# A change to a kernel

A Trainium2 kernel in raw Bass for eight cores. Each change is traced through the code before it is run; then its result is given, and at the end why.

## The inputs

The reference program's inputs, by name, type and shape, before any split over the cores:

~~~text
x: float32 [8, 512, 512]
condB_theta: float32 [8]
condB_phi: float32 [8]
itok_B_34_63: int32 [8]
fside_Bx16xSxS_0: float32 [8, 16, 512, 512]
itok_B_0_15: int32 [8]
condB_dt: float32 [8]
mask_Bx1xSxS_bk0: bool [8, 1, 512, 512]
L1_cond_W_ada: float32 [512, 1024]
L1_cond_b_ada: float32 [1024]
L1_cond_Wq: float32 [512, 512]
L1_cond_bq: float32 [512]
L1_cond_Wk: float32 [512, 512]
L1_cond_bk: float32 [512]
L1_cond_Wv: float32 [512, 512]
L1_cond_bv: float32 [512]
L1_cond_Wo: float32 [512, 512]
L1_cond_bo: float32 [512]
L1_cond_W1: float32 [512, 2048]
L1_cond_b1: float32 [2048]
L1_cond_W2: float32 [2048, 512]
L1_cond_b2: float32 [512]
L1_cond_g2: float32 [512]
L1_cond_beta2: float32 [512]
L2_cond_down_W: float32 [128, 512]
L2_cond_down_b: float32 [128]
L2_cond_up_W: float32 [512, 128]
L2_cond_up_b: float32 [512]
L2_cond_expert_W: float32 [16, 128, 128]
L2_cond_expert_b: float32 [16, 128]
L2_cond_domain_emb: float32 [16, 128]
L2_cond_ln_gamma: float32 [512]
L2_cond_ln_beta: float32 [512]
L3_cond_A_grid: float32 [2, 512, 512]
L3_cond_B_grid: float32 [3, 512, 512]
~~~

## The kernel

This version passes the check below. Parts that the changes do not touch are left out, as marked.

~~~python
import math
from contextlib import ExitStack
import concourse.bass as bass
import concourse.mybir as mybir
from concourse.alu_op_type import AluOpType as ALU
ACT = mybir.ActivationFunctionType
F32 = mybir.dt.float32
F32R = mybir.dt.float32r
BF16 = mybir.dt.bfloat16
I32 = mybir.dt.int32
U8 = mybir.dt.uint8
P = 128
S = 512
D = 512
T = S // P
DT = D // P
HEADS = 16
DH = D // HEADS
GH = P // DH
GROUPS = HEADS // GH
# ... lines 21 to 23 left out
FT = FF // P
QUARTERS = 4
FQ = FT // QUARTERS
# ... lines 27 to 51 left out
EDGE_OWN, EDGE_OTHER = [3.5, -4.5, 2.5, -0.5], [0.5, -1.5, 1.5, -0.5]
LAST = T - 1
W = D + 2
EDGE_ROWS = 2 * LAST
ORDER = (0, LAST, 1, 2)
ENDS = (1, LAST, 2, 0)
JOB_X, JOB_Q0, JOB_K0 = 0, T, T + 1
JOB_V = T + 4
# ... lines 60 to 65 left out
SLOTS = 5
RING = SLOTS * GH
SCORE_BANKS = 3
# ... lines 69 to 73 left out
def slot_project(g, which):
    if g == 1:
        return range(which - 1, which)
    first = g * T * GH - 23 + 7 * which
    return range(first, first + 4)
# ... lines 79 to 81 left out
    if stage == 0:
        return slot_taken(GROUPS - 1, 1) + 1 + (len(OUTPUT_GROUPS[0]) + 1) * j + j // 3
    return (OUTPUT_GROUPS[stage][-1] + 1) * T * GH + 2 + GH * j
# ... lines 85 to 91 stand in the diff
    return JOB_QK + 2 * (g - 2) if g >= 2 else JOB_Q0 + 2 * g
def job_k(g):
    return job_q(g) + 1
def by_rows(array):
    return array.rearrange("(p t) d -> p t d", t=T)
def identity(nc, pool, padded, ident, zeroed):
    nc.gpsimd.memset(padded[:, :], 0.0).then_inc(zeroed, 1)
    pool.wait_ge(zeroed, 1)
    return nc.gpsimd.affine_select(out=ident[:, :], in_=ident[:, :], compare_op=ALU.not_equal, fill=1.0,
# ... lines 101 to 104 left out
class Shared:
    def __init__(self, nc, ctx):
        def sb(name, shape, dt=F32):
            return ctx.enter_context(nc.sbuf_tensor(name, shape, dt))
        def sem(name):
            return ctx.enter_context(nc.semaphore(name))
        self.padded = sb("padded", [P, P + 2 * PAD])
        self.ident = self.padded[:, PAD:PAD + P]
        self.weights = sb("weights", [P, QUARTERS, 2 * DT * D], F32R)
        self.x1 = sb("x1", [P, T, D])
        self.raw = sb("raw", [P, DT, D])
        self.columns = sb("columns", [P, COLUMNS])
        self.ints = self.columns[:, COL_INTS:COL_INTS + 2].bitcast(I32)
        self.scalars = self.columns[:, COL_SCALARS:COL_SCALARS + 3]
# ... lines 119 to 125 left out
        self.banks = [ctx.enter_context(nc.psum_tensor(f"shared{i}", [P, 512], F32)) for i in range(SCORE_BANKS)]
    def slot(self, n, part, tiles=DT):
        size = DT * D
# ... lines 129 to 135 stand in the diff
            return at.enter_context(nc.sbuf_tensor("at_" + name, shape, dt))
        def sem(name):
            return ctx.enter_context(nc.semaphore("at_" + name))
        def bank(name):
            return ctx.enter_context(nc.psum_tensor("at_" + name, [P, 512], F32))
        ident, x1, raw = shared.ident, shared.x1, shared.raw
        stats, moments, rstd = shared.stats, shared.moments, shared.rstd
        wv, wq, wk, xt = ([shared.slot(n, part) for part in range(2)] for n in (SLOT_V, SLOT_QW, SLOT_KW, SLOT_X))
# ... lines 144 to 152 stand in the diff
        with ExitStack() as late:
            sb("under_h", [P, 2 * DT * S], at=late)
        stacks = [[sb(f"{n}_stack{i}", [KR, GH, S], F32R) for n in "qk"] for i in range(2)]
        q_stack, k_stack = [s[0] for s in stacks], [s[1] for s in stacks]
        rows = sb("rows", [P, 4, D])
        bv, bo, g2, beta2 = (rows[:, n, :] for n in (ROW_BV, ROW_BO, ROW_G2, ROW_BETA2))
        wo = sb("wo", [P, DT, D])
        masked_add, ident_bf = sb("masked_add", [P, T, S], BF16), sb("ident_bf", [P, P], BF16)
        bq = sb("bq", [P, GROUPS])
        cond_cols = sb("cond_cols", [P, 2 * DT])
        angle, turns, waves = (sb(n, [P, 2, 4]) for n in ("angle", "turns", "waves"))
        unused = sb("unused", [P, 1])
        step_x, silu = sb("step_x", [P, 2]), sb("silu", [P, DT])
        v_sb = sb("v_sb", [P, T, D])
        later_q, later_k = ([sb(f"{n}_{part}", [P, S], F32R)[:, :] for part in ("hi", "lo")] for n in "qk")
        with ExitStack() as early:
            first_q, first_k = ([sb(f"first_{n}_{part}", [P, S], F32R, at=early)[:, :] for part in ("hi", "lo")] for n in "qk")
        ctx_t = sb("ctx_t", [P, GROUPS, S])
# ... lines 171 to 174 left out
        probs = sb("probs", [P, RING, S])
# ... lines 176 to 182 left out
        ps_s = shared.banks
        ps_p = [bank(f"ps_p{i}") for i in range(2)]
        ps_x = [bank(f"ps_x{i}") for i in range(2)]
# ... lines 186 to 192 stand in the diff
        raw_in = [sem(f"raw_in{i}") for i in range(3)]
# ... lines 194 to 200 stand in the diff
        unshifted_made, values_rounded = sem("unshifted_made"), sem("values_rounded")
        mask_made, bias_masked = sem("mask_made"), sem("bias_masked")
        rounded, weights_rounded = sem("rounded"), sem("weights_rounded")
        queries_split, keys_split, values_split = sem("queries_split"), sem("keys_split"), sem("values_split")
        stacked = [[sem(f"{n}_stacked{i}") for n in "qk"] for i in range(2)]
        job_filled, job_taken = sem("job_filled"), sem("job_taken")
# ... lines 207 to 209 left out
        recip_made, recip_ready, recip_spread, recip_copied = sem("recip_made"), sem("recip_ready"), sem("recip_spread"), sem("recip_copied")
        ctx_ready, ctx_taken = sem("ctx_ready"), sem("ctx_taken")
        hid_scaled, divisor_made, hid_taken = sem("hid_scaled"), sem("divisor_made"), sem("hid_taken")
# ... lines 213 to 224 stand in the diff
            engine.dma_start(probs[:, slot * GH:(slot + 1) * GH, :],
                             bias_tiles[g * GH:(g + 1) * GH, t].rearrange("h p k -> p h k")).then_inc(bias_landed[slot], 16)
        def bias_seen(engine, s):
            engine.wait_ge(bias_landed[s % SLOTS], 16 * (s // SLOTS + 1))
        def job_bank(n):
            if n < JOB_Q0:
                return (ps_m, ps_s[2], ps_s[1], ps_s[0])[n]
            if n >= JOB_O[0]:
                return (ps_m, ps_p[0], ps_m, ps_p[1], ps_x[0], ps_p[0], ps_m, ps_x[1])[n - JOB_O[0]]
            if n in (JOB_K0 + 1, JOB_K0 + 2):
                return ps_x[JOB_K0 + 2 - n]
            if n >= JOB_QK or n % 2 == 0:
                return ps_m
            return ps_x[1] if n > JOB_K0 else ps_x[0]
        def in_shape(bank, out):
            return bank[:, :] if len(out.shape) == 2 else bank[:, :].rearrange("p (t n) -> p t n", t=T)
# ... lines 241 to 247 left out
        def stack(engine, g, which, heads):
            parts, out, order = ((q_parts(g), q_stack, (0, 0, 1)), (k_parts(g), k_stack, (0, 1, 0)))[which]
            job = (job_q, job_k)[which](g)
            engine.wait_ge(job_taken, job + 1)
            if g >= 2:
                engine.wait_ge(scores_ready, (g - 1) * T * GH)
            for head in heads:
                for row, part in enumerate(order):
                    engine.dma_start(out[g % 2][row * DH:(row + 1) * DH, head, :].bitcast(F32),
                                     parts[part][head * DH:(head + 1) * DH, :].bitcast(F32)).then_inc(stacked[g % 2][which], 16)
        with nc.Block() as block:
            @block.sync
            def _(sp):
                sp.dma_start(shared.columns[:, :], a["columns"]).then_inc(trig_in, 16)
                sp.dma_start(ada_row[:, :], a["L1_cond_b_ada"].rearrange("(o n) -> o n", o=1)).then_inc(row_in, 16)
                for i in range(2):
                    sp.dma_start(x1[:, i * HX:(i + 1) * HX, :], by_rows(a["x"])[:, i * HX:(i + 1) * HX, :]).then_inc(x_in[i], 16)
                for i in range(DT):
                    sp.dma_start(w_ada[:, i, :], a["L1_cond_W_ada"][i * P:(i + 1) * P]).then_inc(ada_in[i], 16)
# ... lines 267 to 272 left out
                def load_w1(q):
                    if q:
                        sp.wait_ge(shared.w1_split, DT * q)
                    sp.dma_start(raw[:, :, :], a["L1_cond_W1"][:, q * D:(q + 1) * D].rearrange("(t p) n -> p t n", p=P)).then_inc(shared.w1_in, 16)
                for s in range(STEPS):
                    if s < SLOTS:
                        load_bias(sp, s)
                    else:
                        sp.wait_ge(probs_turned, GH * (s - SLOTS) + GH)
                    if s == 0:
                        sp.dma_start(rows[:, ROW_BV:ROW_BO + 1, :], a["attention_rows"][ROW_BV:ROW_BO + 1].partition_broadcast(P)).then_inc(rows_in, 16)
# ... lines 284 to 292 stand in the diff
                sp.wait_ge(shared.w1_split, DT * QUARTERS)
                sp.dma_start(raw[:, :, :], a["L1_cond_W2"][0:D].rearrange("(t p) n -> p t n", p=P)).then_inc(shared.w2_in[0], 16)
            @block.gpsimd
            def _(pool):
                g_ = nc.gpsimd
                identity(nc, pool, shared.padded, ident, zeroed).then_inc(shared.ident_made, 1)
                g_.memset(shared.power[:, :], -0.5).then_inc(shared.ident_made, 1)
                g_.memset(shared.eps[:, :], EPS).then_inc(shared.ident_made, 1)
                def inverse_deviation(n):
                    t = n % T
                    pool.wait_ge(stats_made, 2 * n + 2)
                    g_.tensor_tensor(rstd[:, t:t + 1], moments[:, t, 1:2], shared.eps[:, :], ALU.add).then_inc(rstd_chain, 1)
                    pool.wait_ge(rstd_chain, n + 1)
                    g_.tensor_tensor(rstd[:, t:t + 1], rstd[:, t:t + 1], shared.power[:, :], ALU.pow).then_inc(rstd_made, 1)
                def masked(u):
# ... lines 308 to 310 left out
                    g_.tensor_tensor(tile, tile, masked_add[:, s % T, :], ALU.add).then_inc(bias_masked, 1)
# ... lines 312 to 319 left out
                for t in range(T):
                    pool.wait_ge(residual_scaled, t + 1)
                    g_.tensor_tensor(x1[:, t, :], x1[:, t, :], bo, ALU.add).then_inc(residual_made, 1)
# ... lines 323 to 331 left out
            def _(dve):
# ... lines 333 to 338 left out
                v.memset(ones[:, :], 1.0).then_inc(ones_made, 1)
# ... lines 340 to 342 left out
                for c in range(2):
                    v.tensor_scalar(angle[:, c, 0:HT], shared.columns[:, COL_FREQ:COL_FREQ + HT], step_x[:, 1:2], None,
                                    ALU.mult).then_inc(chain, 1)
# ... lines 346 to 348 left out
                for c in range(2):
                    then(v.tensor_scalar(turns[:, c, :], angle[:, c, :], 1 / (2 * math.pi), 0.25 * c, ALU.mult, ALU.add))
                then(v.tensor_scalar(turns[:, :, :], turns[:, :, :], ROUND, None, ALU.add))
                then(v.tensor_scalar(turns[:, :, :], turns[:, :, :], ROUND, None, ALU.subtract))
                for part in (TWO_PI_A, TWO_PI_B, TWO_PI_C):
                    then(v.scalar_tensor_tensor(angle[:, :, :], turns[:, :, :], -part, angle[:, :, :], ALU.mult, ALU.add))
                then(v.tensor_scalar(angle[:, 1, :], angle[:, 1, :], math.pi / 2, None, ALU.add))
                v.tensor_scalar(angle[:, :, :], angle[:, :, :], PI_IN, -PI_IN, ALU.min, ALU.max).then_inc(waved, 1)
                then(v.tensor_scalar(bq[:, :], bq_raw, DH ** -0.5, None, ALU.mult))
                dve.wait_ge(row_in, 16)
                v.tensor_scalar(ada_row[:, 0:D], ada_row[:, 0:D], 1.0, None, ALU.add).then_inc(ones_made, 1)
                dve.wait_ge(shared.ident_made, 3)
                v.tensor_copy(ident_bf[:, :], ident[:, :]).then_inc(consts, 1)
# ... lines 362 to 368 stand in the diff
                        v.scalar_tensor_tensor(second, second, cos, rot[:, 1, c, half, :], ALU.mult, ALU.subtract).then_inc(rotated, 1)
                def take_stats(i):
                    for t in range(i * HX, (i + 1) * HX):
                        dve.wait_ge(rotated, 4 * i + 4)
                        v.bn_stats(stats[:, t, :], x1[:, t, :]).then_inc(stats_made, 1)
                        dve.wait_ge(stats_made, 2 * t + 1)
                        v.bn_aggr(moments[:, t, :], stats[:, t, :]).then_inc(stats_made, 1)
                def standardise(i):
                    for t in range(i * HX, (i + 1) * HX):
                        dve.wait_ge(rstd_made, t + 1)
                        v.tensor_scalar(x1[:, t, :], x1[:, t, :], moments[:, t, 0:1], rstd[:, t:t + 1],
                                        ALU.subtract, ALU.mult).then_inc(x_ready, 1)
                rotate(0)
                take_stats(0)
                rotate(1)
# ... lines 384 to 396 stand in the diff
                    if bias is None:
                        v.tensor_tensor(lo, source, hi.bitcast(F32), ALU.subtract).then_inc(hid_taken if job in JOB_H else job_taken, 1)
                    else:
                        v.scalar_tensor_tensor(lo, source, bias, hi.bitcast(F32), ALU.add, ALU.subtract).then_inc(job_taken, 1)
                def rest_q(g):
                    take_rest(job_q(g), T + 2 * g + 1, q_parts(g)[1], q_parts(g)[0], bq[:, g:g + 1])
                def rest_k(g):
# ... lines 404 to 409 stand in the diff
                                           xt[0][:, t, :].bitcast(F32), ALU.mult, ALU.subtract).then_inc(unshifted_made, 1)
                    dve.wait_ge(unshifted_made, t + 1)
                    v.tensor_scalar(xt[1][:, t, :], unshifted[:, t, :], cond_cols[:, DT + t:DT + t + 1], None, ALU.add).then_inc(job_taken, 1)
                dve.wait_ge(weights_rounded, QUERIES_ROUNDED)
# ... lines 414 to 421 stand in the diff
                    if t == 0:
                        dve.wait_ge(rows_in, 16)
                    dve.wait_ge(job_filled, JOB_V + t + 1)
                    v.tensor_tensor(v_sb[:, t, :], job_bank(JOB_V + t)[:, :], bv, ALU.add).then_inc(job_taken, 1)
                def bias_and_max(u):
                    s, head = u // GH, u % GH
                    dve.wait_ge(scores_ready, u + 1)
                    if u in ON_POOL:
                        dve.wait_ge(bias_masked, ON_POOL.index(u) + 1)
# ... lines 431 to 433 left out
                    v.tensor_tensor_reduce(tile, ps_s[u % SCORE_BANKS][:, :], tile, -1.0, 3.0e38, ALU.add, ALU.min,
# ... lines 435 to 442 left out
                def spoil(s):
                    dve.wait_ge(scores_biased, GH * (s + 1))
                    v.tensor_scalar(spoilt[s % 2][:, :], neg_max[s % 2][:, :], 1.0e10, 0.0, ALU.mult, ALU.mult).then_inc(recip_made, 1)
# ... lines 446 to 450 left out
                def join_spoilt(s):
                    dve.wait_ge(recip_made, 2 * s + 2)
                    v.tensor_tensor(recip[s % 2][:, :], recip[s % 2][:, :], spoilt[s % 2][:, :], ALU.add).then_inc(recip_ready, 1)
                def take_ctx(s):
                    g, t = s // T, s % T
                    dve.wait_ge(recip_copied, s + 1)
                    v.tensor_tensor(ctx_t[:, g, t * P:(t + 1) * P], ps_ctx[s % 2], recip_b[s % 2][:, :],
                                    ALU.mult).then_inc(ctx_taken, 1)
                def round_w1(q, t):
                    if t == 0:
                        last = (JOB_V + T - 1, job_q(GROUPS - 1), job_k(GROUPS - 1), job_k(GROUPS - 1))[q]
                        dve.wait_ge(job_filled, last + 1)
                        dve.wait_ge(shared.w1_in, 16 * q + 16)
                    v.tensor_copy(shared.slot(q, 0)[:, t, :], raw[:, t, :]).then_inc(shared.w1_rounded, 1)
                def new_x1_a(stage, j):
# ... lines 466 to 468 left out
                    else:
                        dve.wait_ge(job_taken, n - T + 1)
                    dve.wait_ge(job_filled, n + 1)
                    v.tensor_tensor(x1[:, j, :], job_bank(n)[:, :], x1[:, j, :], ALU.add).then_inc(job_taken, 1)
                def new_x1(j):
                    dve.wait_ge(job_taken, JOB_OA + T * (EARLY_STAGES - 1) + j + 1)
                    dve.wait_ge(job_filled, JOB_O[j] + 1)
                    v.tensor_tensor(x1[:, j, :], job_bank(JOB_O[j])[:, :], x1[:, j, :], ALU.add).then_inc(job_taken, 1)
                    dve.wait_ge(job_taken, JOB_O[j] + 1)
                    v.bn_stats(stats[:, j, :], x1[:, j, :]).then_inc(stats_made, 1)
                    dve.wait_ge(stats_made, 2 * (T + j) + 1)
                    v.bn_aggr(moments[:, j, :], stats[:, j, :]).then_inc(stats_made, 1)
                def scale_normal(j):
# ... lines 482 to 485 left out
                    v.scalar_tensor_tensor(normed[j], x1[:, j, :], moments[:, j, 0:1], g2,
                                           ALU.subtract, ALU.mult).then_inc(hid_scaled, 1)
                def rest_h(j):
                    take_rest(JOB_H[j], T + 2 * GROUPS + j + 1, columns_of(h[1], j), columns_of(h[0], j))
                last_steps = UNITS + TAKE + 2
# ... lines 491 to 498 stand in the diff
                    if t % GH == 0 and 1 <= step <= STEPS:
                        join_spoilt(step - 1)
# ... lines 501 to 513 left out
                    for q, at in enumerate(W1_AT):
                        if 0 <= t - at - 1 < DT and q not in W1_ON_POOL:
# ... lines 516 to 536 left out
            def _(act):
                def round_job(job, out, bias=0.0):
                    if job in JOB_H:
                        act.wait_ge(hid_filled, JOB_H.index(job) + 1)
                    else:
                        act.wait_ge(job_filled, job + 1)
                    source = in_shape(job_bank(job), out)
                    nc.scalar.activation(out, source, ACT.Identity, bias=bias).then_inc(rounded, 1)
# ... lines 545 to 558 left out
                def take_turned(u):
# ... lines 560 to 563 left out
                    nc.scalar.copy(probs_t[s % 2][:, head, :, :].rearrange("p t k -> p (t k)"),
                                   ps_p[u % 2][:, :]).then_inc(turned_taken[u % 2], 1)
                def copy_recip(s):
# ... lines 567 to 569 left out
                    nc.scalar.copy(recip_b[s % 2][:, :], ps_recip[s % 2]).then_inc(recip_copied, 1)
                act.wait_ge(ones_made, 1)
                nc.scalar.activation(unused[0:1, :], ones[:, 0:1], ACT.Sin)
                act.wait_ge(waved, 1)
                nc.scalar.activation(waves[:, :, :], angle[:, :, :], ACT.Sin).then_inc(waved, 1)
                def turn_x(i):
                    half = slice(i * HX, (i + 1) * HX)
# ... lines 577 to 588 stand in the diff
                    nc.scalar.activation(w[0], source, ACT.Identity, scale=scale).then_inc(weights_rounded, 1)
                def round_x(t):
# ... lines 591 to 600 stand in the diff
                act.wait_ge(mask_landed, 16)
                nc.scalar.activation(masked_add[:, :, :], mask_in[:, :, :], ACT.Identity, scale=MASKED).then_inc(mask_made, 1)
                nc.scalar.activation(unused[:, :], shared.power[:, :], ACT.Exp)
# ... lines 604 to 606 left out
                for t in range(UNITS + TAKE):
# ... lines 608 to 610 left out
                        if t == slot_taken(g, 1):
                            round_k(g)
                    if 0 <= t - TAKE < UNITS and (t - TAKE) % GH not in DVE_HEADS:
# ... lines 614 to 621 stand in the diff
                    if t >= CONTEXT and (t - CONTEXT) % GH == 0:
                        copy_recip((t - CONTEXT) // GH)
                for s in range((UNITS + TAKE - CONTEXT - 1) // GH + 1, STEPS - 1):
                    copy_recip(s)
                def make_divisor(j):
# ... lines 627 to 629 left out
                    nc.scalar.activation(divisors[j], ident[:, :], ACT.Identity, scale=rstd[:, j:j + 1]).then_inc(divisor_made, 1)
# ... lines 631 to 638 left out
            def _(pe):
                def bank_free(n):
                    before = [k for k in range(n) if job_bank(k) is job_bank(n)]
                    if before:
                        pe.wait_ge(job_taken, before[-1] + 1)
# ... lines 644 to 647 left out
                def job(n, products, first=0, last=None):
                    last = len(products) if last is None else last
                    if first == 0:
                        bank_free(n)
                    for k in range(first, last):
                        lhs, rhs = products[k]
                        product = nc.tensor.matmul(job_bank(n)[:, :], lhs, rhs, start=(k == 0), stop=(k == len(products) - 1))
                    if last == len(products):
                        product.then_inc(job_filled, 1)
# ... lines 657 to 663 left out
                def turn_tile(n, source):
                    bank_free(n)
                    for t in range(DT):
                        last = nc.tensor.transpose(job_bank(n)[:, t * P:(t + 1) * P], source[:, t * P:(t + 1) * P], ident[:, :])
                    last.then_inc(job_filled, 1)
                def scores(u):
                    s, head = u // GH, u % GH
                    g, t = s // T, s % T
                    if u == 0:
                        pe.wait_ge(mask_made, 1)
                        pe.wait_ge(consts, 1)
                        pe.wait_ge(job_taken, JOB_K0 + 1)
# ... lines 676 to 694 left out
                def turn(u):
                    pe.wait_ge(probs_ready, u + 1)
                    if u < 2:
                        pe.wait_ge(residual_scaled, T)
                    if u >= 2:
                        pe.wait_ge(turned_taken[u % 2], u // 2)
                    for t in range(T):
                        last = nc.tensor.transpose(ps_p[u % 2][:, t * P:(t + 1) * P],
                                                   probs[:, u % RING, t * P:(t + 1) * P], ident[:, :])
                    last.then_inc(probs_turned, 1)
                def context(s):
                    g = s // T
                    if s < 2:
                        pe.wait_ge(job_taken, JOB_V + T)
# ... lines 709 to 712 left out
                    for t in range(T):
                        for head in range(GH):
                            col = g * P + head * DH
                            last = nc.tensor.matmul(ps_ctx[s % 2][head * DH:(head + 1) * DH, :], v_sb[:, t, col:col + DH],
                                                    probs_t[s % 2][:, head, t, :], start=(t == 0), stop=(t == T - 1))
                    last.then_inc(ctx_ready, 1)
                def spread(s):
                    pe.wait_ge(recip_ready, s + 1)
                    for head in range(GH):
                        last = nc.tensor.matmul(ps_recip[s % 2][head * DH:(head + 1) * DH, :],
                                                recip[s % 2][:, head:head + 1].to_broadcast([P, DH]), ident[:, :],
                                                start=True, stop=True)
                    last.then_inc(recip_spread, 1)
                def turn_normed(j):
# ... lines 727 to 730 left out
                    for last, source, matrix in ((False, beta2, ident[:, :]), (True, normed[j], divisors[j])):
# ... lines 732 to 734 left out
                        for t in range(DT):
                            product = nc.tensor.matmul(job_bank(n)[:, t * P:(t + 1) * P], source[:, t * P:(t + 1) * P], matrix,
                                                       start=not last and t == 0, stop=last and t == DT - 1)
# ... lines 738 to 747 left out
                def keep_warm(count):
                    for _ in range(count):
                        nc.tensor.matmul(ps_ctx[0], ident[:, :], ident[:, :], start=True, stop=True)
                pe.wait_ge(shared.ident_made, 3)
                keep_warm(WARM_UP[0])
                def cond_rows(lhs, rhs, start=False, stop=False):
# ... lines 754 to 777 stand in the diff
                        if j == T - 1:
                            turned.then_inc(job_filled, 1)
                keep_warm(WARM_UP[-1])
                for which, landed in ((1, KEYS_ROUNDED), (0, QUERIES_ROUNDED)):
# ... lines 782 to 785 left out
                    for t in range(DT):
                        pe.wait_ge(job_taken, JOB_X + t + 1)
# ... lines 788 to 825 left out
EXPERTS_AT = (FQ - 1, FQ, 2 * FQ - 1, 2 * FQ)
FED = SCORE_BANKS
FIRST_TOKENS, LAST_TOKENS = slice(0, S // 2), slice(S // 2, S)
def feed(nc, shared, h, i, tokens):
# ... lines 830 to 832 left out
    for k, (lhs, rhs) in enumerate(pairs):
        last = nc.tensor.matmul(shared.banks[i % SCORE_BANKS][:, tokens], lhs, rhs, start=(k == 0 and tokens.start == 0),
                                stop=(k == len(pairs) - 1 and tokens.stop == S))
    return last
def feed_forward(nc, a, shared, h, out_dram):
    with ExitStack() as ctx:
        def sb(name, shape, dt=F32, at=ctx):
            return at.enter_context(nc.sbuf_tensor("ff_" + name, shape, dt))
        def sem(name):
            return ctx.enter_context(nc.semaphore("ff_" + name))
        def bank(name):
            return ctx.enter_context(nc.psum_tensor("ff_" + name, [P, 512], F32))
        ident, x1, raw, columns = shared.ident, shared.x1, shared.raw, shared.columns
# ... lines 846 to 869 left out
        LOWER = 32
# ... lines 871 to 891 left out
        row_chain, rows_made, cols_made, edge_chain = sem("row_chain"), sem("rows_made"), sem("cols_made"), sem("edge_chain")
# ... lines 893 to 905 left out
        with nc.Block() as block:
            @block.sync
            def _(sp):
                def load_w2(n, out):
                    sp.dma_start(out[:, :, :], a["L1_cond_W2"][n * D:(n + 1) * D].rearrange("(t p) n -> p t n", p=P)).then_inc(shared.w2_in[n % 2], 16)
# ... lines 911 to 933 left out
                def load_edge(n, edge, row):
                    first = edge * LOWER + 2 * n
                    sp.dma_start(edge_rows[first:first + 2, :], by_row[row:row + 1, ORDER[n], :, :]).then_inc(edge_in, 16)
                for n in range(LAST):
                    sp.wait_ge(rows_made, 2 * n + 2)
# ... lines 939 to 941 left out
                for n, t in enumerate(ENDS):
                    sp.wait_ge(out_ready, n + 1)
                    sp.dma_start(by_rows(out_dram)[:, t, :], x1[:, t, :]).then_inc(stored, 16)
                sp.wait_ge(stored, 16 * T)
            @block.gpsimd
            def _(pool):
                g_ = nc.gpsimd
                pool.wait_ge(rows_in, 16)
                for n, t in enumerate(ORDER):
                    pool.wait_ge(turned, n + 1)
                    g_.tensor_tensor(x1[:, t, :], x1[:, t, :], up_b, ALU.add).then_inc(x2_biased, 1)
                    if n == LAST:
                        pool.wait_ge(rows_made, 2 * LAST)
                        g_.tensor_tensor(neighbours[:, :], dn(t - 1), up(t + 1), ALU.add).then_inc(neighbours_made, 1)
                    pool.wait_ge(stats_made, 2 * n + 2)
                    g_.tensor_tensor(rstd[:, t:t + 1], moments[:, t, 1:2], shared.eps[:, :], ALU.add).then_inc(rstd_chain, 1)
# ... lines 958 to 965 left out
                    for u in range(2):
                        g_.tensor_tensor(cols[:, u, 1:D + 1], by_col[:, t, u, :], x1[:, t, :], ALU.mult).then_inc(cols_made, 1)
                    pool.wait_ge(centred, n + 1)
                    g_.tensor_tensor(centre[:, t, :], centre[:, t, :], x1[:, t, :], ALU.mult).then_inc(centre_made, 1)
                pool.wait_ge(centre_made, CENTRES[LAST] - 1)
                pool.wait_ge(neighbours_made, 1)
                g_.tensor_tensor(centre[:, t, :], centre[:, t, :], neighbours[:, :], ALU.add).then_inc(centre_made, 1)
            @block.vector
            def _(dve):
# ... lines 975 to 997 left out
                def rest_w2(n, half, split):
                    dve.wait_ge(w2_rounded, n + 1)
                    tiles = slice(half * FQ // 2, (half + 1) * FQ // 2)
                    v.tensor_tensor(shared.slot(n, 1)[:, tiles], (raw, raw2)[n % 2][:, tiles, :], shared.slot(n, 0)[:, tiles].bitcast(F32),
                                    ALU.subtract).then_inc(split, 1)
# ... lines 1003 to 1006 left out
                def downwards(grids, before):
                    dve.wait_ge(grid_chain, before)
                    v.scalar_tensor_tensor(grids[:, :, 1, :], grids[:, :, 1, :], 2.0, grids[:, :, 0, :],
                                           ALU.mult, ALU.subtract).then_inc(grid_chain, 1)
                for i in range(FT):
# ... lines 1012 to 1020 left out
                    if i in EXPERTS_AT:
                        first = EXPERTS_AT.index(i) * FQ
# ... lines 1023 to 1036 left out
                def add(out, first, second):
# ... lines 1038 to 1068 left out
                def row_fields(n):
# ... lines 1070 to 1073 left out
                    v.scalar_tensor_tensor(q[:, 1:D + 1], mix_grid[:, :], quarter_dt[:, 0:1], f, ALU.mult, ALU.mult).then_inc(row_chain, 1)
                    for field_of in (dn, up):
                        v.scalar_tensor_tensor(field_of(t), field_of(t), half_dt[:, 0:1], f, ALU.mult, ALU.mult).then_inc(row_chain, 1)
                    dve.wait_ge(row_chain, before + 1)
                    v.tensor_tensor(q[:, 0:W:D + 1], q[:, 1:D + 1:D - 1], q[:, 2:D:D - 3], ALU.subtract).then_inc(row_chain, 1)
                    dve.wait_ge(row_chain, before + 4)
                    v.scalar_tensor_tensor(q[:, 0:W:D + 1], q[:, 0:W:D + 1], 3.0, q[:, 3:D - 1:D - 5], ALU.mult, ALU.add).then_inc(row_chain, 1)
                    dve.wait_ge(row_chain, before + 5)
                    v.tensor_tensor(last_slope if n == LAST else slope[:, :], q[:, 2:W], q[:, 0:D], ALU.subtract).then_inc(row_chain, 1)
# ... lines 1083 to 1085 left out
                    v.scalar_tensor_tensor(dn(t), slope[:, :], -1.0, dn(t), ALU.mult, ALU.add).then_inc(rows_made, 1)
                    add(up(t), slope[:, :], up(t)).then_inc(rows_made, 1)
                def edge_columns(n):
                    dve.wait_ge(cols_made, 2 * n + 2)
                    for c, (out, first) in enumerate(((0, 1), (D + 1, D + 1 - T))):
                        v.tensor_tensor(col_p[:, c, :, :], cols[:, :, first:first + T],
                                        edges[:, c, :].rearrange("p (a k) -> p a k", a=2), ALU.mult).then_inc(edge_chain, 1)
                    for c, out in enumerate((0, D + 1)):
                        dve.wait_ge(edge_chain, 4 * n + c + 1)
                        v.tensor_reduce(cols[:, 1 - c, out:out + 1], col_p[:, c, :, :], mybir.AxisListType.XY, ALU.add).then_inc(edge_chain, 1)
                def add_columns(n, u, signal):
# ... lines 1097 to 1103 left out
                    v.scalar_tensor_tensor(c, neighbours_of, half_dt[:, 0:1], c, ALU.mult, ALU.add).then_inc(signal, 1)
# ... lines 1105 to 1122 left out
            def _(act):
                def round_w2(n):
                    act.wait_ge(ff_filled, FQ * (n + 1))
                    act.wait_ge(shared.w2_in[n % 2], 16 * (n // 2 + 1))
                    nc.scalar.copy(shared.slot(n, 0), (raw, raw2)[n % 2][:, :, :]).then_inc(w2_rounded, 1)
                for i in range(FT):
# ... lines 1129 to 1131 left out
                    for out in (act32[:, i % 2, :], acts[0][:, i, :]):
                        nc.scalar.activation(out, ps_f[i % 3][:, :], ACT.Gelu_apprx_sigmoid,
                                             bias=columns[:, COL_B1 + i:COL_B1 + i + 1]).then_inc(gelu_made, 1)
# ... lines 1135 to 1138 left out
                for n, t in enumerate(ORDER):
                    act.wait_ge(turned, n + 1)
                    nc.scalar.copy(x2t[:, :, :].rearrange("p t n -> p (t n)"), ps_t[:, :]).then_inc(x2t_taken, 1)
                    act.wait_ge(down_done, n + 1)
                    nc.scalar.activation(low[:, :], ps_d[:, 0:P], ACT.Gelu,
                                         bias=columns[:, COL_DOWN_B:COL_DOWN_B + 1]).then_inc(low_made, 1)
                    act.wait_ge(mix_done, n + 1)
                    nc.scalar.activation(mixed[:, :], ps_d[:, P:2 * P], ACT.Identity, bias=shift[:, 0:1]).then_inc(mixed_made, 1)
                    act.wait_ge(grids_made, 2)
                    nc.scalar.activation(centre[:, t, :], centre[:, t, :], ACT.Identity, scale=minus_half_dt[:, 0:1], bias=1.0).then_inc(centred, 1)
                    act.wait_ge(f_made, n + 1)
                    nc.scalar.copy(x1[:, t, :], ps_u[:, :]).then_inc(f_copied, 1)
                act.wait_ge(up_done, T)
                for n, diagonal in enumerate(slope_diagonals):
                    weight = columns[:, COL_EDGE + 4 + n:COL_EDGE + 5 + n]
                    nc.scalar.activation(diagonal, ident[:, :], ACT.Identity, scale=weight).then_inc(slope_diagonals_made, 1)
                for t in ENDS:
# ... lines 1156 to 1164 left out
                    nc.scalar.activation(x1[:, t, :], tile, ACT.Relu).then_inc(out_ready, 1)
            @block.tensor
            def _(pe):
                for i in range(FT):
# ... lines 1169 to 1172 left out
                    last = feed(nc, shared, h, i, LAST_TOKENS if i < FED else slice(0, S))
                    last.then_inc(ff_filled, 1)
                def turn_x2(n):
# ... lines 1176 to 1178 left out
                    for k in range(DT):
                        last = nc.tensor.transpose(ps_t[:, k * P:(k + 1) * P], x1[:, ORDER[n], k * P:(k + 1) * P], ident[:, :])
                    last.then_inc(turned, 1)
                def down(n):
# ... lines 1183 to 1185 left out
                    for k in range(DT):
                        last = nc.tensor.matmul(ps_d[:, 0:P], down_t[:, k, :], x2t[:, k, :], start=(k == 0), stop=(k == DT - 1))
                    last.then_inc(down_done, 1)
# ... lines 1189 to 1199 left out
                for n, t in enumerate(ORDER):
                    if n >= 2:
                        pe.wait_ge(x2_made, n - 1)
                    for i in range(FT):
# ... lines 1204 to 1211 left out
                        for k, (lhs, rhs) in enumerate(three([acts[k][:, i, t * P:(t + 1) * P] for k in range(2)],
                                                             [w2[i // FQ][k][:, i % FQ, :] for k in range(2)])):
                            last = nc.tensor.matmul(acc[n % 2][:, :], lhs, rhs, start=(i == 0 and k == 0), stop=(i == FT - 1 and k == 2))
                    last.then_inc(acc_filled, 1)
                def add_to(out, matrix, rows_of, start=False, stop=False):
                    return nc.tensor.matmul(out[:, :], matrix, rows_of, start=start, stop=stop)
                def keep_warm(n):
                    for _ in range(KEEP_WARM[n]):
                        nc.tensor.matmul(ps_t[:, 0:P], ident[:, :], ident[:, :], start=True, stop=True)
                turn_x2(LAST)
                pe.wait_ge(rows_made, 2 * 2)
# ... lines 1223 to 1231 left out
                pe.wait_ge(rows_made, 2 * LAST)
# ... lines 1233 to 1238 left out
                add_to(mid_out, half_diagonal[:, :], cols[:, 1, 0:D]).then_inc(cols_read, 1)
# ... lines 1240 to 1253 left out
                add_to(mid_out, ident[:, :], last_slope, stop=True).then_inc(mid_filled, 1)
# ... lines 1255 to 1257 left out
WHOLE = ['L1_cond_W_ada', 'L1_cond_b_ada', 'L1_cond_Wq', 'L1_cond_Wk', 'L1_cond_Wv', 'L1_cond_Wo', 'L1_cond_W1',
         'L1_cond_W2', 'L1_cond_b2', 'L3_cond_A_grid', 'L3_cond_B_grid']
def constants():
    import numpy as np
    own, other = EDGE_OWN, EDGE_OTHER
# ... lines 1263 to 1265 left out
    for n, t in enumerate(ORDER):
        for edge, pair in enumerate(weights(t)):
            row = (0, P - 1)[edge]
# ... lines 1269 to 1288 left out
def kernel(**inputs):
# ... lines 1290 to 1292 left out
    given = {n: np.asarray(x) for n, x in inputs.items()}
    made = constants()
    def column(vector):
        return vector.reshape(-1, P).T
    def keys_by_tile(array):
        return array.reshape(*array.shape[:-1], P, T).swapaxes(-1, -2).reshape(array.shape)
    same = {n: given[n] for n in WHOLE}
    shared_columns = np.concatenate([column(given["L1_cond_b1"]), column(given["L1_cond_bq"]), column(given["L1_cond_bk"]),
                                      column(given["L2_cond_down_b"]), column(made["freqs"]),
                                      given["L2_cond_expert_b"].T, given["L2_cond_domain_emb"].T, made["edge_diagonals"]], axis=1)
    same["attention_rows"] = np.stack([given["L1_cond_bv"], given["L1_cond_bo"], given["L1_cond_g2"], given["L1_cond_beta2"]])
    same["adapter_rows"] = np.stack([given["L2_cond_up_b"], given["L2_cond_ln_gamma"], given["L2_cond_ln_beta"]])
    same["experts_t"] = given["L2_cond_expert_W"].transpose(2, 0, 1)
    same["down_t"], same["up_t"] = given["L2_cond_down_W"].T, given["L2_cond_up_W"].T
    same.update({n: made[n] for n in ("expert_ids", "edge_weights", "edge_rows")})
    def columns_of(c):
        ints = np.array([given["itok_B_34_63"][c], given["itok_B_0_15"][c]], np.int32).view(np.float32)
# ... lines 1310 to 1318 stand in the diff
    nc = bacc.Bacc("TRN2", target_bir_lowering=False, num_devices=1, dynamic_dma_scratch_size=512)
    args = {n[3:]: nc.dram_tensor(n, x.shape, mybir.dt.from_np(x.dtype), kind="ExternalInput").ap()
            for n, x in per_core[0].items()}
    out = nc.dram_tensor("out_0", (S, D), F32, kind="ExternalOutput").ap()
    program(nc, args, out)
    results = run_bass_kernel_spmd(nc, per_core, core_ids=list(range(CORES))).results
    return np.stack([r["out_0"] for r in results])
~~~

## The check

Each version is built for the chip and then run in the instruction-level simulator with its race detector on. The run must end, and the outputs must be finite and agree with the reference within bounds. A version can fail by a data race, a semaphore race, a deadlock, NaN or inf, wrong values, a read of memory that it has not written, or a refusal by the build. The simulator fills memory that was never written with NaN and refuses most reads of bytes that still belong to an earlier tile.

## Change 1, to the kernel above

~~~diff
--- before.py
+++ after.py
@@ -85,7 +85,7 @@
 def slot_o(j):
     return UNITS + (0, GH, GH + 2, GH + 3)[j]
 W1_ON_POOL = (0, QUARTERS - 1)
-W1_AT, W1_LOADED = (14, 30, 43, 53), (SLOTS - 1, 8, 11, 14)
+W1_AT, W1_LOADED = (14, 30, 43, 53), (8, 11, 14)
 W1_FIRST_REST = 23
 ON_POOL = range(3, UNITS, 2)
 def job_q(g):
@@ -129,7 +129,7 @@
         return self.weights[:, n, part * size:(part + 1) * size].rearrange("p (t n) -> p t n", t=tiles)
 SLOT_V, SLOT_QW, SLOT_KW, SLOT_X = range(4)
 KEYS_ROUNDED, QUERIES_ROUNDED = 1, 2
-WARM_UP, KEEP_WARM = (24, 0, 0, 2, 2, 4), (4, 6)
+WARM_UP, KEEP_WARM = (16, 10, 0, 0, 2, 2, 12), (4, 6)
 def attention(nc, a, shared, h):
     with ExitStack() as ctx:
         def sb(name, shape, dt=F32, at=ctx):
@@ -144,9 +144,10 @@
         bq_raw, bk = (shared.columns[:, c:c + GROUPS] for c in (COL_BQ, COL_BK))
         KR = 3 * DH
         with ExitStack() as early:
-            w_ada = sb("w_ada", [P, DT, 2 * D], at=early)
             rot = sb("rot", [P, 2, 2, T, P], at=early)
             unshifted = rot[:, :, :, :, :].rearrange("p a b t n -> p (a b t n)").rearrange("p (t n) -> p t n", t=DT)
+            diagonal = unshifted[:, 0:2, :].rearrange("p c (t n) -> p c t n", t=DT)
+            w_ada = sb("w_ada", [P, DT, 2 * D], at=early)
             mask_in = sb("mask_in", [P, T, S], U8, at=early)
             ada_row = sb("ada_row", [1, 2 * D], at=early)
             ones = sb("ones", [1, P], at=early)
@@ -186,7 +187,6 @@
         ps_ctx, ps_recip = ([bank[:, n * P:(n + 1) * P] for bank in ps_x] for n in range(2))
         ps_m = bank("ps_m")
         scale_row, shift_row = ps_p
-        ps_cols = ps_x[1][:, 0:2 * DT]
         trig_in, row_in, rows_in, wo_in = sem("trig_in"), sem("row_in"), sem("rows_in"), sem("wo_in")
         norm_rows_in = sem("norm_rows_in")
         ada_in = [sem(f"ada_in{i}") for i in range(DT)]
@@ -194,7 +194,7 @@
         x_in, mask_landed = [sem(f"x_in{i}") for i in range(2)], sem("mask_landed")
         bias_landed = [sem(f"bias_landed{i}") for i in range(SLOTS)]
         zeroed, consts, chain, waved = sem("zeroed"), sem("consts"), sem("chain"), sem("waved")
-        ones_made, cond_made, cond_taken, rows_made = sem("ones_made"), sem("cond_made"), sem("cond_taken"), sem("rows_made")
+        ones_made, cond_made, cond_chain, cond_taken = sem("ones_made"), sem("cond_made"), sem("cond_chain"), sem("cond_taken")
         turned_x, rotated = sem("turned_x"), sem("rotated")
         stats_made, rstd_chain, rstd_made, x_ready = sem("stats_made"), sem("rstd_chain"), sem("rstd_made"), sem("x_ready")
         residual_made, residual_chain, residual_scaled = sem("residual_made"), sem("residual_chain"), sem("residual_scaled")
@@ -213,12 +213,12 @@
         hid_filled = sem("hid_filled")
         STACKS = 16 * 3 * GH
         FIRST, SECOND = range(GH // 2), range(GH // 2, GH)
-        STACK_AT = {SLOTS - 1: [(g, 0, heads) for g in range(2) for heads in (FIRST, SECOND)]}
+        STACK_AT = {}
         for n in range(2, GROUPS):
             for after, which, heads in zip((3, 4, 5, 6), (0, 0, 1, 1), (FIRST, SECOND) * 2):
                 STACK_AT.setdefault((n - 1) * T + after, []).append((n, which, heads))
         bias_tiles = a["fside_Bx16xSxS_0"].rearrange("h (p t) k -> h t p k", t=T)
-        x4 = x1[:, :, :].rearrange("p t (f c) -> p t f c", c=4)
+        x4 = x1[:, :, :].rearrange("p t (c f) -> p t c f", c=4)
         HX = T // 2
         def load_bias(engine, s):
             g, t, slot = s // T, s % T, s % SLOTS
@@ -284,9 +284,13 @@
                     for group, which, heads in STACK_AT.get(s, []):
                         stack(sp, group, which, heads)
                     if s in W1_LOADED:
-                        load_w1(W1_LOADED.index(s))
+                        load_w1(W1_LOADED.index(s) + 1)
                     if s == SLOTS - 1:
+                        stack(sp, 0, 0, range(GH))
+                        load_w1(0)
+                        stack(sp, 1, 0, range(GH))
                         sp.dma_start(wo[:, :, :], by_tiles("L1_cond_Wo")).then_inc(wo_in, 16)
+                        stack(sp, 1, 1, range(GH))
                         sp.dma_start(shared.ids[:, :], a["expert_ids"].partition_broadcast(P)).then_inc(shared.expert_in, 16)
                         sp.dma_start(shared.experts[:, :, :], a["experts_t"]).then_inc(shared.expert_in, 16)
                         sp.dma_start(rows[:, ROW_G2:ROW_BETA2 + 1, :], a["attention_rows"][ROW_G2:ROW_BETA2 + 1].partition_broadcast(P)).then_inc(norm_rows_in, 16)
@@ -362,7 +366,7 @@
                 def rotate(i):
                     half = slice(i * HX, (i + 1) * HX)
                     for c in range(2):
-                        first, second = x4[:, half, :, 2 * c], x4[:, half, :, 2 * c + 1]
+                        first, second = x4[:, half, 2 * c, :], x4[:, half, 2 * c + 1, :]
                         cos = waves[:, 1, HT + c:HT + c + 1]
                         dve.wait_ge(turned_x, 4 * i + 2 * c + 2)
                         v.scalar_tensor_tensor(first, first, cos, rot[:, 0, c, half, :], ALU.mult, ALU.add).then_inc(rotated, 1)
@@ -384,13 +388,25 @@
                 standardise(0)
                 take_stats(1)
                 standardise(1)
+                def take_columns():
+                    dve.wait_ge(cond_made, 1)
+                    for c, row in enumerate((scale_row, shift_row)):
+                        v.tensor_tensor(diagonal[:, c, :, :], row[:, :].rearrange("p (n t) -> p t n", t=DT),
+                                        ident[:, :].rearrange("p (o n) -> p o n", o=1).to_broadcast([P, DT, P]), ALU.mult).then_inc(cond_chain, 1)
+                    for c in range(2):
+                        dve.wait_ge(cond_chain, c + 1)
+                        v.tensor_reduce(cond_cols[:, c * DT:(c + 1) * DT], diagonal[:, c, :, :],
+                                        mybir.AxisListType.X, ALU.add).then_inc(cond_taken, 1)
+                    dve.wait_ge(cond_taken, 2)
+                def in_order(row):
+                    return row.rearrange("p (f c) -> p f c", c=4)
                 def scale_residual(t):
                     if t == 0:
-                        dve.wait_ge(job_filled, JOB_X + DT)
-                        dve.wait_ge(rows_made, 1)
-                    v.tensor_tensor(x1[:, t, :], x1[:, t, :], scale_row[:, :], ALU.mult).then_inc(residual_chain, 1)
+                        dve.wait_ge(job_taken, JOB_X + DT)
+                    v.tensor_tensor(in_order(unshifted[:, t, :]), x1[:, t, :].rearrange("p (c f) -> p f c", c=4),
+                                    in_order(scale_row[:, :]), ALU.mult).then_inc(residual_chain, 1)
                     dve.wait_ge(residual_chain, t + 1)
-                    v.tensor_tensor(x1[:, t, :], x1[:, t, :], shift_row[:, :], ALU.add).then_inc(residual_scaled, 1)
+                    v.tensor_tensor(x1[:, t, :], unshifted[:, t, :], shift_row[:, :], ALU.add).then_inc(residual_scaled, 1)
                 def take_rest(job, nth, lo, hi, bias=None):
                     dve.wait_ge(rounded, nth)
                     source = in_shape(job_bank(job), lo)
@@ -404,6 +420,7 @@
                     take_rest(job_k(g), T + 2 * g + 2, k_parts(g)[1], k_parts(g)[0], bk[:, g:g + 1])
                 def columns_of(part, j):
                     return part[:, :, j * P:(j + 1) * P]
+                take_columns()
                 for t in range(DT):
                     dve.wait_ge(rounded, t + 1)
                     v.scalar_tensor_tensor(unshifted[:, t, :], job_bank(JOB_X + t)[:, :], cond_cols[:, t:t + 1],
@@ -414,8 +431,6 @@
                 v.scalar_tensor_tensor(wq[1], raw_q, DH ** -0.5, wq[0].bitcast(F32), ALU.mult, ALU.subtract).then_inc(queries_split, 1)
                 dve.wait_ge(raw_in[2], 16)
                 v.tensor_copy(wv[0], raw_v).then_inc(values_rounded, 1)
-                for t in range(HX):
-                    scale_residual(t)
                 rest_q(0)
                 rest_k(0)
                 def take_v(t):
@@ -491,8 +506,9 @@
                 for t in range(last_steps):
                     if t < UNITS:
                         bias_and_max(t)
-                    if HX <= t + HX < T:
-                        scale_residual(t + HX)
+                    if t < HX:
+                        for i in range(t * HX, (t + 1) * HX):
+                            scale_residual(i)
                     if 0 <= t - TAKE < UNITS and (t - TAKE) % GH in DVE_HEADS:
                         take_turned(t - TAKE)
                     step = t // GH - 1
@@ -577,12 +593,12 @@
                     act.wait_ge(x_in[i], 16)
                     for c in range(2):
                         sin = waves[:, 0, HT + c:HT + c + 1]
-                        nc.scalar.activation(rot[:, 0, c, half, :], x4[:, half, :, 2 * c + 1], ACT.Identity, scale=sin).then_inc(turned_x, 1)
-                        nc.scalar.activation(rot[:, 1, c, half, :], x4[:, half, :, 2 * c], ACT.Identity, scale=sin).then_inc(turned_x, 1)
+                        nc.scalar.activation(rot[:, 0, c, half, :], x4[:, half, 2 * c + 1, :], ACT.Identity, scale=sin).then_inc(turned_x, 1)
+                        nc.scalar.activation(rot[:, 1, c, half, :], x4[:, half, 2 * c, :], ACT.Identity, scale=sin).then_inc(turned_x, 1)
                 act.wait_ge(waved, 2)
-                turn_x(0)
                 nc.scalar.activation(silu[:, :].rearrange("p (c t) -> p c t", c=2), waves[:, :, 0:HT],
                                      ACT.Silu).then_inc(waved, 1)
+                turn_x(0)
                 turn_x(1)
                 def round_weights(landed, source, w, scale=1.0):
                     act.wait_ge(landed, 16)
@@ -591,10 +607,8 @@
                     act.wait_ge(job_filled, JOB_X + t + 1)
                     nc.scalar.activation(xt[0][:, t, :], job_bank(JOB_X + t)[:, :], ACT.Identity, scale=cond_cols[:, t:t + 1],
                                          bias=cond_cols[:, DT + t:DT + t + 1]).then_inc(rounded, 1)
-                act.wait_ge(cond_made, 1)
-                nc.scalar.copy(cond_cols[:, :], ps_cols).then_inc(cond_taken, 1)
                 round_weights(raw_in[1], raw_k, wk)
-                act.wait_ge(cond_taken, 1)
+                act.wait_ge(cond_taken, 2)
                 for t in range(DT):
                     round_x(t)
                 round_weights(raw_in[0], raw_q, wq, DH ** -0.5)
@@ -614,8 +628,8 @@
                         take_turned(t - TAKE)
                     if t < UNITS:
                         exponent(t)
-                    if t < 2 * GH:
-                        stack(act, t // GH, 1, [t % GH])
+                    if t < GH:
+                        stack(act, 0, 1, [t])
                     if t >= TAKE and (t - TAKE) % GH == GH - 1 and (t - TAKE) // GH + SLOTS < STEPS:
                         act.wait_ge(probs_turned, t - TAKE + 1)
                         load_bias(act, (t - TAKE) // GH + SLOTS)
@@ -754,24 +768,16 @@
                     for c, out in enumerate((scale_row, shift_row)):
                         last = nc.tensor.matmul(out[:, :], lhs, rhs[:, c * D:(c + 1) * D], start=start, stop=stop)
                     return last
-                def cond_columns(lhs, rhs, start=False, stop=False):
-                    for n in range(2 * DT):
-                        last = nc.tensor.matmul(ps_cols[:, n:n + 1], lhs[:, n * P:(n + 1) * P], rhs, start=start and n == 0,
-                                                stop=stop and n == 2 * DT - 1)
-                    return last
                 pe.wait_ge(ones_made, 2)
-                cond_columns(ada_row, ones[:, 0:1], start=True)
                 cond_rows(ones[:, :], ada_row, start=True)
+                keep_warm(WARM_UP[1])
                 pe.wait_ge(waved, 3)
                 for t in range(DT):
                     pe.wait_ge(ada_in[t], 16)
-                    columns = cond_columns(w_ada[:, t, :], silu[:, t:t + 1], stop=t == LAST)
-                    if t == LAST:
-                        columns.then_inc(cond_made, 1)
                     made = cond_rows(silu[:, t:t + 1].to_broadcast([P, P]), w_ada[:, t, :], stop=t == LAST)
-                made.then_inc(rows_made, 1)
+                made.then_inc(cond_made, 1)
                 for j in range(T):
-                    keep_warm(WARM_UP[1 + j])
+                    keep_warm(WARM_UP[2 + j])
                     pe.wait_ge(x_ready, j + 1)
                     for t in range(DT):
                         turned = nc.tensor.transpose(job_bank(JOB_X + t)[:, j * P:(j + 1) * P], x1[:, j, t * P:(t + 1) * P], ident[:, :])
@@ -1310,9 +1316,15 @@
         scalars = np.array([given["condB_theta"][c], given["condB_phi"][c], given["condB_dt"][c]], np.float32)
         rows = np.broadcast_to(np.concatenate([scalars, ints]), (P, 5))
         return np.concatenate([shared_columns, rows], axis=1)
+    def by_component(array, axis):
+        shape = array.shape
+        split = array.reshape(*shape[:axis], shape[axis] // 4, 4, *shape[axis + 1:])
+        return split.swapaxes(axis, axis + 1).reshape(shape)
+    for n in ("Wq", "Wk", "Wv"):
+        same["L1_cond_" + n] = by_component(given["L1_cond_" + n], 0)
     per_core = []
     for c in range(CORES):
-        own = {"x": given["x"][c], "fside_Bx16xSxS_0": keys_by_tile(given["fside_Bx16xSxS_0"][c]),
+        own = {"x": by_component(given["x"][c], 1), "fside_Bx16xSxS_0": keys_by_tile(given["fside_Bx16xSxS_0"][c]),
                "mask": keys_by_tile(given["mask_Bx1xSxS_bk0"][c, 0]),
                "columns": columns_of(c)}
         per_core.append({f"in_{n}": np.ascontiguousarray(x) for n, x in {**same, **own}.items()})
~~~

### Trace

1. Hunks, in order.
 - `W1_LOADED` loses its first entry, and `load_w1(0)` moves into the `s == SLOTS - 1` block.
 - `WARM_UP` grows from six entries to seven.
 - Allocation: `rot` now comes before `w_ada`, and the view `diagonal` is new.
 - `ps_cols` goes. Semaphore `rows_made` goes and `cond_chain` comes.
 - `STACK_AT` starts empty, and `x4` becomes component-major.
 - SP stacks group 0 q, group 1 q and group 1 k.
 - `rotate` and `turn_x` are reindexed.
 - `take_columns` is new, and `scale_residual` now goes through `unshifted`.
 - The residual calls move to steps t = 0 and 1.
 - ACT: Silu moves earlier, the `ps_cols` copy is removed, and k is stacked for group 0 only.
 - PE: `cond_columns` is removed.
 - Host: x columns and Wq/Wk/Wv rows are permuted.

2. Permutation. `by_component` sends old index 4f+c to c*128+f.
 - `x4[:, half, 2*c, :]` is [128, 2, 128], matching `rot[:, 0, c, half, :]`.
 - Transpose tile t, partition p holds old feature 4p+t. `take_columns` forms `row[4n+t] * ident[p, n]` and sums over n, giving row[4p+t] in `cond_cols[p, c*DT+t]`. This agrees with the rows of Wq, Wk and Wv.
 - The residual reads x1 as "p (c f) -> p f c" and writes original order, so x1 then meets the unpermuted `shift_row` and Wo. The values agree.

3. Legality of `take_columns`. `tensor_tensor` takes one PSUM input (a row) and one SBUF input (`ident`); the Trainium skill allows VectorE at most one tensor input from PSUM. Each `scale_residual` instruction also has one PSUM input. `unshifted` is 4 x 512, so `unshifted[:, 0:2, :]` gives exactly [128, 2, 4, 128].

4. Does `diagonal` overwrite `rot` that is still being read? `take_stats(1)` waits `rotated` >= 8, so all eight rotations have finished. The last ACT writes were covered by `turned_x` >= 8. The products are awaited with `cond_chain` 1 and 2. Both reductions are awaited by `dve.wait_ge(cond_taken, 2)` before `unshifted[:, 0, :]` is written. This closes.

5. Conditioning chain on PE. `cond_rows(..., start=True)` opens groups in the two `ps_p` banks. `keep_warm(10)` then writes `ps_ctx[0]`, in `ps_x[0]`, another bank, so its clear of written-bits cannot reach them. `made.then_inc(cond_made, 1)` follows the last matmul. `waved` reaches 3 as DVE 1, Sin 2, Silu 3, and Silu now merely precedes `turn_x(0)`. ACT's `cond_taken` >= 2 is met by the two DVE reductions. `WARM_UP[2 + j]` reads entries 2 to 5, and `[-1]` is 12. Nothing cycles here.

6. Stack counts. Group 0 q: SP issues 4 heads x 3 rows = 12 DMAs, 192. Group 0 k: ACT at t = 0..3, also 192. Group 1 q and k: SP, 192 each. Each equals `STACKS` = 16*3*4. `stack(sp, 1, 1, ...)` waits `job_taken` >= 8; the five first bias tiles were already issued, so SP holds back nothing printed as needed for that job.

7. `load_w1(0)` now follows a wait for `job_taken` >= 5 instead of 7. Is `raw` still read? The lines binding `raw_q`, `raw_k` and `raw_v` are left out, as is the one that increments `values_split`. DVE's printed reads of `raw_q` and `raw_v` come before `rest_q(0)`. The place stays undecided and carries no finding.

8. Removed residual waits. `job_filled >= JOB_X + DT` becomes `job_taken >= JOB_X + DT`, which is later, so the transposes have read x1. `rows_made` is covered by the `cond_made` wait in `take_columns`. PE's `turn(u)` for u < 2 still waits `residual_scaled` >= T before reusing `ps_p`. DVE reaches T in step 1, as it did before. This holds.

9. Lifetime of `unshifted`. Before, its last use came before `job_taken` = 4. Now `scale_residual` writes and reads it in steps 0 and 1. It belongs to `early`, closed before the later allocations. Who owns those bytes then?
 - `rot` is 2*2*4*128*4 = 8192 bytes, now the first tensor of `early`: offsets 0 to 8 KiB.
 - `w_ada` is 16 KiB: 8 to 24 KiB.
 - After `early`, `with ExitStack() as late:` holds only `sb("under_h", ...)`, 16 KiB, and by its indentation closes before `stacks`.
 - `stacks` is then four tensors of 4*512*4 = 8 KiB from the same base. `stacks[0][0]`, the q stack of group 0, is at 0 to 8 KiB.
 The idiom that lets `ctx_t` follow the closed `first_q`/`first_k` block works the same way. As printed, `unshifted[:, t, :]` is head t of `q_stack[0]` on partitions 0 to 95.

10. Does anything order the two uses? SP writes `q_stack[0]` after `engine.wait_ge(job_taken, 5)`. That proves the xt use of `unshifted` over, but says nothing of the residual, which runs later.
 - At t = 0 DVE runs `bias_and_max(0)`, which needs scores from that stack, and only then writes `unshifted` 0 and 1.
 - At t = 1 it writes 2 and 3.
 - Scores for steps s = 2 and 3 still belong to group 0 and read the same q stack.
 No wait on `residual_scaled` stands in `stack`. In the old order `rot` lay at 16 to 24 KiB, the q stack of group 1, and died before that stack's wait for `job_taken` >= 7.

11. Could `under_h` hold the first 16 KiB back? Then `unshifted` would lie below the stacks and the swap would be sound. The printed `with` closes it before the next allocation, and how `program` places `h` is left out. That leaves real doubt, since the swap looks made for such a reserve.

12. Weighing. Values, counts and PSUM use close. The exposed place is `unshifted`, live in steps 0 and 1 over bytes that the printed allocation gives to group 0's q stack: DVE writes there beside PE reads with no wait between. The forecast is a data race, with the reserve in step 11 as the way it could pass.

Verdict before the run: it fails with a data race (chance of passing: 42 in 100).

### Result

The version read memory that it had not written, or went out of bounds.

~~~text
RuntimeError: Attempt to read data for sbuf tensor at_rot (id: 20) accessed memory that's potentially conflicting with
  - at_q_stack0 (line 136, 
~~~

## Trying a fix

Steps 9 and 10 found this: the refused `at_rot` read is `unshifted` in `scale_residual`, over `at_q_stack0`; the message is cut after `line 136,`. Moving `rot` onto group 1's q stack needs its loads to wait for `residual_scaled`; group 0's cannot, since `bias_and_max(0)` comes first.

~~~diff
--- before.py
+++ after.py
@@ -145,8 +145,8 @@
         KR = 3 * DH
         with ExitStack() as early:
+            w_ada = sb("w_ada", [P, DT, 2 * D], at=early)
             rot = sb("rot", [P, 2, 2, T, P], at=early)
             unshifted = rot[:, :, :, :, :].rearrange("p a b t n -> p (a b t n)").rearrange("p (t n) -> p t n", t=DT)
             diagonal = unshifted[:, 0:2, :].rearrange("p c (t n) -> p c t n", t=DT)
-            w_ada = sb("w_ada", [P, DT, 2 * D], at=early)
             mask_in = sb("mask_in", [P, T, S], U8, at=early)
             ada_row = sb("ada_row", [1, 2 * D], at=early)
@@ -250,4 +250,6 @@
             job = (job_q, job_k)[which](g)
             engine.wait_ge(job_taken, job + 1)
+            if g == 1:
+                engine.wait_ge(residual_scaled, T)
             if g >= 2:
                 engine.wait_ge(scores_ready, (g - 1) * T * GH)
~~~

`rot` returns to 16 to 24 KiB, and SP overwrites it only after four residual increments. Those need steps 0 and 1, hence group 0's stacks and the first bias tiles, all issued earlier, so no printed cycle appears. No allocation grows. The main doubt is a second fault hidden so far: the earlier `load_w1(0)` may meet a left-out reader of `raw`, as step 7 leaves open. Chance of passing: 76 in 100.

The patched version passed the check.

The run confirms the swap and the new wait together, not either alone; it was not run on a chip. They cure the fault, giving up `rot` first and holding SP's group 1 stacks, and what follows on SP, for the residual. Two statements of the try are wrong: that group 0's loads cannot wait, and that the residual needs group 0's stacks, issued earlier. ACT issues `stack(act, 0, 1, [t])` only after `exponent(t)`, so units 0 and 1, which the residual follows on DVE, very likely need none of these stacks. This rests on the left-out bodies of `scores` and `exponent`.

## Why change 1 failed

The rule is in the check: most reads of bytes that still belong to another tile are refused. Before the change the residual worked in place on `x1`, and the last use of `rot` was the xt split, complete before the q stack of group 1 waits for `job_taken` >= 7.

A chip could be harmed, by the code: nothing orders SP's DMAs into group 0's q stack against the residual, so either can overwrite the other's data.

The trace in hindsight. Steps 9 and 10 reached the overlap and the missing order. Step 12 forecast a data race, where the run reported a refused read. It weighed only DVE's writes against PE's reads, and its "no wait between" is not shown for that pair: `turn(0)` waits for `residual_scaled` >= T, as step 8 says, and the order of `scores` and `turn` on PE is left out. The next line of the same function, `v.tensor_tensor(x1[:, t, :], unshifted[:, t, :], shift_row[:, :], ALU.add)`, reads the bytes back as `rot` while nothing keeps SP's fill away. A refused read should have been weighed beside the race.

Step 10 also holds a false step: that `bias_and_max(0)` needs scores from that stack. The printed `scores(0)` waits for `job_taken` >= 6, and ACT issues head 0 of group 0's k stack only after `exponent(0)`. The body of `exponent` is left out, but it very likely follows those scores, so a first unit that needed the stacks would never start, in the passing kernel as well. The fill is therefore not ordered before the residual by those scores.

Step 11 left open that `under_h` might hold the first 16 KiB. The printed `with` closes it before `stacks`, and the message confirms the overlap. That doubt explains the 42.

Step 7 left `load_w1(0)` undecided; the patched version keeps its new place and passed, so the check found no fault there.

To carry over. When a change gives a scratch view from a closed allocation block a later use, add up its offset, find which later tensor takes those bytes, and compare that tensor's first write with the new last use. If nothing orders the two, a read-back through the old name can be refused as a stale tile, whether or not a race is reported.
